# A change to a kernel

A Trainium2 kernel in raw Bass. Each change is traced through the code before it is run; then its result is given, and at the end why.

## The inputs

From the reference program:

~~~python
kernel_name = 'mk_sandwich_d1_jaxref_r4_c7c149'
~~~

The reference program's inputs, by name, type and shape:

~~~text
L0_attn_x: float32 [2, 4096, 256]
L0_attn_rms_w: float32 [256]
L0_attn_W_in: float32 [256, 1024]
L0_attn_conv_w: float32 [512, 1, 4]
L0_attn_conv_b: float32 [512]
L0_attn_W_x: float32 [512, 544]
L0_attn_W_dt: float32 [512, 512]
L0_attn_A_log: float32 [512, 16]
L0_attn_W_out: float32 [512, 256]
L0_ffn_router_w1: float32 [256, 128]
L0_ffn_router_w2: float32 [128, 16]
L0_ffn_w1: float32 [16, 256, 512]
L0_ffn_w2: float32 [16, 256, 512]
L0_ffn_w3: float32 [16, 512, 256]
~~~

## The kernel

This version passes the check below. Parts that the changes do not touch are left out, as marked.

~~~python
from contextlib import ExitStack
import concourse.bass as bass
from concourse import mybir
ALU = mybir.AluOpType
ACT = mybir.ActivationFunctionType
AX = mybir.AxisListType
F32 = mybir.dt.float32
U32 = mybir.dt.uint32
P = 128
T = 512
SUB = T // P
DM = 256
DI = 512
NS = 16
TAPS = 4
KC = DM // P
DC = DI // P
UNITS = 64
QUADS = UNITS // 4
EPS = 1e-5
# ... lines 21 to 23 left out
CAP = 64
FC = DFF // P
CW = DM + 4
AHEAD = 2
HALO = TAPS - 1
XW = T + HALO
# ... lines 30 to 55 stand in the diff
    if t == UNITS - 1:
        return t - 2
# ... lines 58 to 60 left out
def atleast(eng, sem, value):
    if isinstance(value, int) and value <= 0:
        return
    eng.wait_ge(sem, value)
def sandwich(nc, x, rms_w, W_in, conv_w, conv_b, W_x, W_dt, A_log, W_out, r_w1, r_w2, w1, w2, w3, out):
    B, S, _ = x.shape
    assert B == 2 and S % T == 0
    TILES = B * (S // T)
    xf = x.rearrange("b s d -> (b s) d")
    outf = out.rearrange("b s d -> (b s) d")
    hid_dram = nc.dram_tensor("hidden_scratch", [B * S, DM], F32, kind="Internal").ap()
    acc_dram = nc.dram_tensor("combine_scratch", [B * S, CW], F32, kind="Internal").ap()
    lg_dram = nc.dram_tensor("logits_scratch", [B * E, S], F32, kind="Internal").ap()
    bc_dram = nc.dram_tensor("bc_scratch", [2, 2, 4, 4, T], F32, kind="Internal").ap()
    tab_dram = nc.dram_tensor("token_table", [B * E * (P // (B * E)) * CAP, 1], U32, kind="Internal").ap()
    with ExitStack() as whole:
        def sem(name):
            return whole.enter_context(nc.semaphore(name))
        ident = whole.enter_context(nc.sbuf_tensor("ident", [P, P], F32))
# ... lines 80 to 83 left out
def scan_layers(nc, sem, TILES, S, ident, mhalf, xf, outf, rms_w, W_in, conv_w, conv_b, W_x, W_dt, A_log, W_out,
                r_w1, r_w2, hid_dram, acc_dram, lg_dram, bc_dram):
    with ExitStack() as ctx:
        def sb(name, shape, dt=F32):
            return ctx.enter_context(nc.sbuf_tensor(name, shape, dt))
        def ps(name, shape):
            return ctx.enter_context(nc.psum_tensor(name, shape, F32))
        pa = ps("pa", [P, 3, T])
        pb = ps("pb", [P, 2, T])
        py = ps("py", [P, T])
        pp = ps("pp", [P, T])
        po = ps("po", [P, T])
# ... lines 96 to 98 left out
        w_bc = sb("w_bc", [P, DC, 2 * NS])
        w_out = sb("w_out", [P, DC, DM])
        rw1 = sb("rw1", [P, KC, ROUTER])
        rw2 = sb("rw2", [P, E])
        cb = sb("cb", [P, DC])
        rms = sb("rms", [P, KC])
# ... lines 105 to 114 stand in the diff
        rs = sb("rs", [P, 2 * SUB])
        mean = sb("mean", [P, SUB])
        nm = sb("nm", [P, SUB])
        pad = sb("pad", [P, 1], U32)
        r1 = sb("r1", [P, 2, SUB])
# ... lines 120 to 126 stand in the diff
        c_rep = sb("c_rep", [P, 2, 4, T])
        bq = sb("bq", [P, 2, 4, T])
# ... lines 129 to 131 left out
        st2 = sb("st2", [P, SUB, 6])
        pad2 = sb("pad2", [P, 1], U32)
        mv2 = sb("mv2", [P, SUB, 2])
        var2 = sb("var2", [P, SUB])
# ... lines 136 to 146 stand in the diff
            sem("w_x_loaded"), sem("w_in_loaded"), sem("conv_loaded"), sem("w_dt_loaded"), sem("a_log_loaded"),
            sem("w_out_loaded"), sem("zeros_stored"))
        s_id, s_const, s_sel, s_zero, s_win, s_nega = (
# ... lines 150 to 154 left out
        s_bd, s_bp = sem("even_inputs_ready"), sem("odd_inputs_ready")
        s_hc, s_sum, s_gate = sem("hc_ready"), sem("y_summed"), sem("y_gated")
        d_x, s_st, s_pw, s_nm, s_xn = (sem("x_loaded"), sem("stats_step"), sem("rstd_ready"), sem("mean_scaled"),
                                       sem("x_normalised"))
# ... lines 159 to 168 stand in the diff
        s_z2, s_x1, d_x1, s_hid, d_hid = (sem("z_normalised"), sem("x1_ready"), sem("x1_stored"), sem("hid_ready"),
                                          sem("hid_stored"))
        s_ht, s_hte, s_rh, s_raw, s_rs, s_w2, s_lg, d_lg = (
            sem("ht_bank"), sem("ht_copied"), sem("router_hidden"), sem("router_copied"), sem("router_silu"),
            sem("logits_bank"), sem("logits_ready"), sem("logits_stored"))
        def rows(i, par):
            if isinstance(i, int):
                return par * S + (i // 2) * T
            return (i - par) * (T // 2) + par * S
# ... lines 178 to 187 left out
        with nc.Block() as block:
            @block.sync
            def _(sp):
                def settled(*values):
                    for value in values:
                        if not isinstance(value, int):
                            sp.compute_val(value)
# ... lines 195 to 210 stand in the diff
                        atleast(sp, s_hc, QUADS * (i - 1))
                        for r in range(4):
# ... lines 213 to 234 stand in the diff
                def post(t, j, par):
                    if t == POST["store_x1"]:
                        sp.wait_ge(s_x1, j + 1)
# ... lines 238 to 244 stand in the diff
                            sp.compute_val(col * 4)
                        sp.wait_ge(s_lg, j + 1)
                        sp.dma_start(lg_dram[par * E:(par + 1) * E, bass.ds(col, T)], ht[0:E, 1, :]).then_inc(d_lg, 16)
                def step(i, par, has_late, has_prev, has_cur, has_next, has_second):
                    for t in range(UNITS):
# ... lines 250 to 257 left out
                        if has_prev:
                            post(t, i - 1, 1 - par)
# ... lines 260 to 266 stand in the diff
                sp.dma_start(cwb, conv_w.rearrange("c o k -> (o c k)").unsqueeze(0).broadcast_to((P, DI * TAPS))).then_inc(d_conv, 16)
                sp.dma_start(cb[:], conv_b.rearrange("(c p) -> p c", p=P), allow_slow_non_contiguous=True).then_inc(d_conv, 16)
# ... lines 269 to 290 left out
            def _(pe):
                def sum_states(quad, i):
                    c, g = quad // 4, quad % 4
                    pe.wait_ge(s_hc, QUADS * i + quad + 1)
                    if g == 0:
                        atleast(pe, s_gate, DC * i + c)
                    for j in range(4):
                        mm = pe.matmul(py[32 * j:32 * j + 32, :], blk[:], h[:, quad % 4, j, :],
                                       start=(g == 0), stop=(g == 3), tile_position=(0, 32 * j))
# ... lines 300 to 306 stand in the diff
                            bank_free("turn", k)
                            for s in range(SUB):
                                mm = pe.transpose(pp[:, s * P:(s + 1) * P], xt[:, s, k * P:(k + 1) * P], ident[:])
                            mm.then_inc(s_pp, 1)
                    for m in range(DC):
                        for n, at in enumerate(PREP["pe_xs"][m]):
                            if t == at:
# ... lines 314 to 319 left out
                                if n == 3:
                                    mm.then_inc(s_pp, 1)
                        if t == PREP["pe_res"][m]:
                            bank_free("res", m)
                            for k in range(KC):
# ... lines 325 to 336 stand in the diff
                                if n == 0:
                                    bank_free("dt", c)
                                for k in (2 * n, 2 * n + 1):
                                    mm = pe.matmul(pp[:], w_dtx[:, k, c * P:(c + 1) * P], xs[:, k, :],
# ... lines 341 to 353 stand in the diff
                            if step == 0:
                                pe.wait_ge(s_gate, DC * j + DC)
                                atleast(pe, s_raw, j)
# ... lines 357 to 362 left out
                            if step % 4 == 3:
                                mm.then_inc(s_wo, 1)
                    for k, at in enumerate(POST["pe_ht"]):
                        if t == at:
                            pe.wait_ge(s_hid, j + 1)
# ... lines 368 to 373 stand in the diff
                                mm = pe.transpose(po[:, s * P:(s + 1) * P], hid[:, s, k * P:(k + 1) * P], ident[:])
                            mm.then_inc(s_ht, 1)
                    for k in range(KC):
                        if t == POST["pe_w1"][k]:
# ... lines 378 to 382 left out
                def logits(j, last):
                    pe.wait_ge(s_rs, j + 1)
                    if last:
                        pe.wait_ge(s_raw, j + 1)
                    else:
                        pe.wait_ge(s_z, 2 * (j + 1) + 2)
# ... lines 389 to 410 stand in the diff
                    if t == PREP["pe_xs"][0][0]:
                        pe.wait_ge(s_win, 2)
                    if t == PREP["pe_xs"][DC - 1][-1] + 1:
# ... lines 414 to 430 left out
                        for j in range(4):
                            for r in range(4):
                                mm = pe.matmul(py[32 * r:32 * r + 32, 16 * j:16 * j + 16], ident[:, 32 * j:32 * j + 32],
                                               a_nat[:].rearrange("p c (g r) -> p r c g", r=4)[:, r],
                                               start=True, stop=True, tile_position=(0, 32 * r))
# ... lines 436 to 442 stand in the diff
                pe.wait_ge(d_wout, 48)
                all_steps(pe, step)
# ... lines 445 to 450 stand in the diff
                            ins = act.activation(xt[:, s, :], xt[:, s, :], ACT.Identity, scale=rs[:, SUB + s:SUB + s + 1],
                                                 bias=nm[:, s:s + 1])
                        ins.then_inc(s_xn, 1)
                def prep(t, i, par):
                    def filled(name, k=0):
                        act.wait_ge(s_pp, NU * i + use(name, k) + 1)
                        return pp[:]
                    for k in range(KC):
                        if t == PREP["act_turn"][k]:
# ... lines 460 to 470 stand in the diff
                            full = filled("xs", m)
                            atleast(act, s_u, DC * i)
                            act.activation(xs[:, m, :], full, ACT.Identity, bias=cb[:, m:m + 1]).then_inc(s_free, 1)
                        if t == PREP["act_res"][m]:
                            full = filled("res", m)
# ... lines 476 to 492 stand in the diff
                    for c in range(DC):
                        if t == PREP["abs"][c]:
                            full = filled("dt", c)
                            atleast(act, d_rep[c], REP_DMAS * i)
                            act.activation(du[:, c, 1, :], full, ACT.Abs).then_inc(s_abs, 1)
                        if t == PREP["exp"][c]:
                            act.wait_ge(s_abs, DC * i + c + 1)
# ... lines 500 to 513 stand in the diff
                            ins = act.activation(z[:, s, :], z[:, s, :], ACT.Identity, scale=rs2[:, s:s + 1],
                                                 bias=nm2[:, s:s + 1])
                        ins.then_inc(s_z2, 1)
                    if t == POST["hid"]:
# ... lines 518 to 523 stand in the diff
                        ins.then_inc(s_hid, 1)
                    for k, at in enumerate(POST["act_ht"]):
                        if t == at:
                            act.wait_ge(s_ht, 2 * j + k + 1)
                            if k == 0:
                                atleast(act, d_lg, 16 * j)
                                atleast(act, s_w2, j)
                            act.copy(ht[:, k, :], po[:]).then_inc(s_hte, 1)
                    if t == POST["raw"]:
                        act.wait_ge(s_rh, j + 1)
                        act.copy(ht[:, 0, :], po[:]).then_inc(s_raw, 1)
                    if t == POST["silu"]:
                        act.wait_ge(s_raw, j + 1)
                        act.activation(ht[:, 0, :], ht[:, 0, :], ACT.Silu).then_inc(s_rs, 1)
                    if t == POST["act_lg"]:
                        act.wait_ge(s_w2, j + 1)
                        act.copy(ht[0:E, 1, :], po[0:E, :]).then_inc(s_lg, 1)
# ... lines 541 to 547 left out
                def step(i, par, has_late, has_prev, has_cur, has_next, has_second):
                    for t in range(UNITS):
# ... lines 550 to 553 left out
                        if has_cur:
                            prep(UNITS + t, i, par)
                        if has_next:
                            prep(t, i + 1, 1 - par)
# ... lines 558 to 573 stand in the diff
                            act.wait_ge(s_wxt, 1 + j)
                            act.copy(wxt[:, j, :], pa[:, j % 2, :]).then_inc(s_wxc, 1)
# ... lines 576 to 588 left out
            def _(v):
                def head(t, i):
                    if t == 0:
# ... lines 592 to 594 left out
                        ins.then_inc(s_st, 1)
                    if t == 1:
                        v.wait_ge(s_st, 3 * i + 1)
                        v.memset(pad[:], 0)
# ... lines 599 to 610 stand in the diff
                        if t == PREP["o1"][c]:
                            v.wait_ge(s_sp, n + 1)
                            v.scalar_tensor_tensor(out=du[:, c, 0, :], in0=pp[:], scalar=0.0, in1=du[:, c, 1, :],
                                                   op0=ALU.max, op1=ALU.add).then_inc(s_free, 1)
# ... lines 615 to 625 stand in the diff
                            ins = v.bn_stats(st2[:, s, :], src[:, s, :])
                        ins.then_inc(s_dp, 1)
                    if at == 1:
                        v.wait_ge(s_dp, 6 * j + base + 1)
                        v.memset(pad2[:], 0)
# ... lines 631 to 641 stand in the diff
                            v.wait_ge(s_wo, 2 * j + half + 1)
                            if half == 0:
                                v.wait_ge(d_xo, 16 * (j + 1))
                                v.wait_ge(s_r1, j + 1)
                                atleast(v, d_x1, 16 * j)
                                atleast(v, s_hid, j)
                            for s in (2 * half, 2 * half + 1):
                                ins = v.scalar_tensor_tensor(out=z[:, s, :], in0=xo[:, s, :], scalar=r1[:, par, s:s + 1],
# ... lines 650 to 656 stand in the diff
                            stats(z, 0, j, k)
                        if t == POST["stats"][1] + k:
                            if k == 0:
                                v.wait_ge(s_x1, j + 1)
                            stats(z, 3, j, k)
                def inputs(quad, i):
# ... lines 663 to 681 stand in the diff
                    v.tensor_tensor_scan(h[:, quad % 4, t % 4, :], pa[:, decay_bank(t), :], bq[:, quad % 2, t % 4, :],
                                         carry[:, par, t:t + 1], ALU.mult, ALU.add).then_inc(s_scan, 1)
                def save(quad, i, par):
                    v.wait_ge(s_scan, UNITS * i + 4 * quad + 4)
# ... lines 686 to 691 left out
                def step(i, par, has_late, has_prev, has_cur, has_next, has_second):
                    for t in range(UNITS):
                        if has_cur:
                            scan(t, i, par)
                        if t == 0 and has_prev:
# ... lines 697 to 706 stand in the diff
                        if has_next:
# ... lines 708 to 713 left out
                        if t % 16 == GATED_AT and t > 16 and has_cur:
                            gated(t // 16 - 1, i, par)
# ... lines 716 to 721 stand in the diff
                v.memset(zeros[:], 0.0).then_inc(s_zero, 1)
                v.memset(carry[:], 0.0).then_inc(s_const, 1)
# ... lines 724 to 730 left out
                for k in range(KC):
                    for tap in range(TAPS):
                        ins = v.tensor_tensor(w_c[:, k, tap, :], w_c[:, k, HALO, :], taps[:, tap], ALU.mult)
                ins.then_inc(s_win, 1)
                for k in range(KC):
                    ins = v.tensor_scalar(w_res[:, k, :], w_res[:, k, :], rms[:, k:k + 1], None, ALU.mult)
# ... lines 737 to 745 stand in the diff
                    prep(t - UNITS, 1, 1)
                    head(t - HEAD_AT, 1)
                v.wait_ge(s_const, 3)
# ... lines 749 to 751 left out
            def _(pool):
                def head(t, i):
                    if t == 3:
# ... lines 755 to 757 left out
                        pool.tensor_tensor(rs[:], var[:], mhalf[:], ALU.pow).then_inc(s_pw, 1)
                        pool.wait_ge(s_pw, i + 1)
                        pool.tensor_tensor(nm[:], mean[:], rs[:, SUB:], ALU.mult).then_inc(s_nm, 1)
# ... lines 761 to 767 stand in the diff
                    for n, at in enumerate(POST["pow"]):
                        if t == at:
                            pool.wait_ge(s_dp, 6 * j + 3 * n + 3)
                            if n == 0:
                                atleast(pool, s_hid, j)
                            else:
                                pool.wait_ge(s_z2, j + 1)
                            pool.tensor_tensor(rs2[:], var2[:], mhalf[:, 0:SUB], ALU.pow).then_inc(s_pw2, 1)
                            pool.wait_ge(s_pw2, 2 * j + n + 1)
# ... lines 777 to 783 stand in the diff
                        pool.wait_ge(d_rep[c], REP_DMAS * (i + 1))
                    if quad == 1:
                        pool.wait_ge(d_brep, BC_DMAS * (i + 1))
                    atleast(pool, s_scan, UNITS * i + 4 * quad - 4)
                    pool.tensor_tensor(bq[:, 1], rep[:, c % 2, :, 1, :],
                                       b_rep[:, g // 2, :].unsqueeze(1).broadcast_to((P, 4, T)), ALU.mult).then_inc(s_bp, 1)
                def states(quad, i, par):
                    if quad == 0:
                        pool.wait_ge(d_crep, BC_DMAS * (i + 1))
                    pool.wait_ge(s_carry, QUADS * i + quad + 1)
                    pool.tensor_tensor(h[:, quad % 4], h[:, quad % 4],
# ... lines 795 to 801 stand in the diff
                        elif t % 4 == 0 and t > 0 and has_cur:
                            states(t // 4 - 1, i, par)
                        if has_late:
# ... lines 805 to 826 left out
def experts(nc, sem, B, S, ident, mhalf, outf, w1, w2, w3, hid_dram, acc_dram, lg_dram, tab_dram):
# ... lines 828 to 831 left out
    RING = 8
    GROUP = 4
    TAKEN = -3.0e38
    with ExitStack() as ctx:
        def sb(name, shape, dt=F32):
            return ctx.enter_context(nc.sbuf_tensor(name, shape, dt))
        def ps(name, shape):
            return ctx.enter_context(nc.psum_tensor(name, shape, F32))
# ... lines 840 to 848 left out
        second = sb("second", [P, 1])
# ... lines 850 to 886 left out
        d_lg, s_k, s_ka, s_kt = sem("lg_loaded"), sem("selection_step"), sem("selection_exp"), sem("selection_spread")
# ... lines 888 to 1185 left out
~~~

## The check

Each version is built for the chip and then run in the instruction-level simulator with its race detector on. The run must end, and the outputs must be finite and agree with the reference within bounds. A version can fail by a data race, a semaphore race, a deadlock, NaN or inf, wrong values, a read of memory that it has not written, or a refusal by the build. The simulator fills memory that was never written with NaN and refuses most reads of bytes that still belong to an earlier tile.

## Change 1, to the kernel above

~~~diff
--- before.py
+++ after.py
@@ -30,26 +30,31 @@
 REP_DMAS = 16 * 16
 BC_DMAS = 4 * 16
 PREP = dict(
-    pe_turn=(-12, -11), act_turn=(-12, -11), halo=-10,
-    pe_xs=((-10, -9, -8, -7), (-6, -5, -4, -3), (0, 1, 2, 3), (4, 5, 6, 7)), act_xs=(-6, -2, 4, 8), silu=9,
-    pe_bc=11, act_bc=12, store_bc=13, load_c=14, load_b=60, sel=(55, 56),
-    pe_dt=((13, 14), (18, 19), (23, 24), (36, 37)), abs=(15, 20, 25, 38), exp=(16, 21, 26, 39), o1=(17, 22, 27, 40),
-    pe_res=(27, 29, 31, 33), act_res=(29, 31, 33, 35), keep_r=24,
-    ln=41, s=(42, 44, 46, 48), o2=(43, 45, 47, 49), o3=(44, 46, 48, 50), u=(45, 47, 49, 51), rep=(51, 63, 79, 95))
+    pe_turn=(-21, -19), act_turn=(-20, -18), halo=-17,
+    pe_xs=((-17, -16, -15, -14), (-12, -11, -10, -9), (-7, -6, -5, -4), (-2, -1, 0, 1)), act_xs=(-12, -7, -2, 3), silu_x=4,
+    pe_bc=(6, 7), act_bc=9, store_bc=10, load_c=11, load_b=60, sel=(58, 55, 111, 115),
+    pe_dt=((10, 11), (16, 17), (22, 23), (36, 37)), abs=(13, 18, 25, 39), exp=(14, 19, 26, 40), o1=(15, 21, 27, 41),
+    pe_res=(28, 30, 32, 34), act_res=(30, 32, 34, 36), silu_g=84, keep_r=24,
+    ln=44, s=(47, 49, 51, 53), o2=(48, 50, 52, 54), o3=(49, 51, 53, 55), u=(50, 52, 54, 56), rep=(52, 63, 79, 95))
 FIRST_SLOT = PREP["pe_turn"][0]
 POST = dict(
     load=-13, pe_out=(9, 10, 11, 12, 15, 16, 19, 20), dve_z=(13, 21), stats=(23, 34), pow=(26, 37), z2=29, x1=31,
-    store_x1=34, hid=40, store_hid=42, pe_ht=(44, 46), act_ht=(45, 47), pe_w1=(49, 50), raw=51, silu=73, pe_w2=85,
-    act_lg=86, store_lg=87)
+    store_x1=34, hid=57, store_hid=59, pe_ht=(60, 62), act_ht=(61, 63), pe_w1=(65, 66), raw=68, silu=84, pe_w2=86,
+    act_lg=88, store_lg=89)
 HEAD_AT = 30
 SUM_AFTER = 10
 GATED_AT = 8
+VECTOR_QUADS = (0, 2, 4, 6, 8, 10, 12, 13, 14, 15)
+POOL_QUADS = (1, 3, 5, 7, 9, 11)
+NV, NP = len(VECTOR_QUADS), len(POOL_QUADS)
+SPREADS = ((0, 0, 0, 15), (2, 1, 2, 14), (1, 0, 13, 12), (3, 0, 15, 13))
 USES = ([("turn", k) for k in range(KC)] + [("xs", m) for m in range(DC)] + [("bc", 0)] + [("dt", c) for c in range(3)]
         + [("res", m) for m in range(DC)] + [("dt", 3)])
 NU = len(USES)
-NFREE = NU + DC
 def use(name, k=0):
     return USES.index((name, k))
+def made_by(quads, quad):
+    return sum(q < quad for q in quads)
 def decay_bank(t):
     return 1 if t == UNITS - 1 else t % 3
 def bank_before(t):
@@ -105,10 +110,12 @@
         a_nat = sb("a_nat", [P, DC, NS])
         neg_a = sb("neg_a", [P, UNITS])
         blk = sb("blk", [P, 32])
-        sel_b = sb("sel_b", [2 * NS, 2, P])
+        sel_b = sb("sel_b", [4 * NS, 4, P])
         zeros = sb("zeros", [P, CW])
         xt = sb("xt", [P, SUB, DM])
-        mid = sb("mid", [P, KC * XW + SUB * DM])
+        xnt = sb("xnt", [P, KC, XW])
+        xo = sb("xo", [P, SUB, DM])
+        eps = sb("eps", [P, 2])
         st = sb("st", [P, SUB, 6])
         mv = sb("mv", [P, SUB, 2])
         var = sb("var", [P, 2 * SUB])
@@ -120,7 +127,7 @@
         halo = sb("halo", [P, 2, KC, HALO])
         xs = sb("xs", [P, DC, T])
         gate = sb("gate", [P, 2, DC, T])
-        bc = sb("bc", [2 * NS, T])
+        bc = sb("bc", [4 * NS, T])
         du = sb("du", [P, DC, 2, T])
         rep = sb("rep", [P, 2, 4, 2, T])
         b_rep = sb("b_rep", [P, 2, T])
@@ -136,11 +143,10 @@
         mean2 = sb("mean2", [P, SUB])
         rs2 = sb("rs2", [P, SUB])
         nm2 = sb("nm2", [P, SUB])
-        hid = sb("hid", [P, SUB, DM])
-        ht = sb("ht", [P, KC, T])
-        xnt = mid[:, 0:KC * XW].rearrange("p (k t) -> p k t", k=KC)
-        xo = mid[:, KC * XW:].rearrange("p (s d) -> p s d", s=SUB)
-        logs = mid[:, 0:DC * T].rearrange("p (c t) -> p c t", c=DC)
+        late = sb("late", [P, DC * T])
+        hid = late[:, 0:SUB * DM].rearrange("p (s d) -> p s d", s=SUB)
+        ht = late[:, SUB * DM:].rearrange("p (k t) -> p k t", k=KC)
+        logs = late[:].rearrange("p (c t) -> p c t", c=DC)
         wxs, wxt, wdt = h[:, 0], h[:, 1], h[:, 2]
         cwb = h[:, 3].rearrange("p q t -> p (q t)")
         d_wx, d_win, d_conv, d_wdt, d_alog, d_wout, d_zero = (
@@ -159,10 +165,11 @@
         s_r1, s_halo = sem("r1_kept"), sem("halo_kept")
         s_pp, s_free = sem("prep_bank_full"), sem("prep_bank_free")
         s_xs, s_sg = sem("xs_ready"), sem("gate_ready")
-        d_bcs, d_crep, d_brep, s_brep = sem("bc_stored"), sem("c_loaded"), sem("b_loaded"), sem("b_spread")
+        d_bcs, d_crep, d_brep, s_brep = (sem("bc_stored"), sem("c_loaded"), sem("b_loaded"),
+                                         [sem(f"b_spread_{n}") for n in range(len(SPREADS))])
         s_abs, s_sp, s_o1, s_ln, s_s, s_o2 = (sem("softplus_abs"), sem("softplus_exp"), sem("softplus_head"),
                                               sem("softplus_ln"), sem("softplus_sum"), sem("softplus_rest"))
-        s_u = sem("u_ready")
+        s_dt, s_u = sem("dt_ready"), sem("u_ready")
         d_rep = [sem(f"rep_loaded_{c}") for c in range(DC)]
         d_xo, s_wo, s_z, s_dp, s_pw2, s_nm2 = (sem("xo_loaded"), sem("out_product"), sem("z_ready"), sem("post_step"),
                                                sem("post_rstd"), sem("post_mean_scaled"))
@@ -195,16 +202,13 @@
                 def load_x(i, par):
                     atleast(sp, s_pp, NU * (i - 1) + KC)
                     sp.dma_start(xt[:], xf[bass.ds(rows(i, par), T), :].rearrange("(s p) d -> p s d", p=P)).then_inc(d_x, 16)
-                def load_xo(i, par, next_tile):
-                    settled(DC * (i + 2), i)
-                    if next_tile:
-                        sp.wait_ge(s_o2, DC * (i + 2))
+                def load_xo(i, par):
                     atleast(sp, s_x1, i)
-                    sp.dma_start(xo, xf[bass.ds(rows(i, par), T), :].rearrange("(s p) d -> p s d", p=P)).then_inc(d_xo, 16)
+                    sp.dma_start(xo[:], xf[bass.ds(rows(i, par), T), :].rearrange("(s p) d -> p s d", p=P)).then_inc(d_xo, 16)
                 def prep(t, i, par):
                     if t == PREP["store_bc"]:
-                        sp.wait_ge(s_free, NFREE * i + use("bc") + 1)
-                        sp.dma_start(bc_dram[par].rearrange("w g r t -> (w g r) t"), bc[:]).then_inc(d_bcs, 16)
+                        sp.wait_ge(s_free, NU * i + use("bc") + 1)
+                        sp.dma_start(bc_dram[par].rearrange("w g r t -> (w g r) t"), bc[32 * par:32 * par + 32, :]).then_inc(d_bcs, 16)
                     if t == PREP["load_c"]:
                         settled(16 * (i + 1), QUADS * (i - 1))
                         sp.wait_ge(d_bcs, 16 * (i + 1))
@@ -213,22 +217,22 @@
                             sp.dma_start(c_rep[32 * r:32 * r + 32, par],
                                          bc_dram[par, 1, :, r, :].unsqueeze(0).broadcast_to((32, 4, T))).then_inc(d_crep, 16)
                     if t == PREP["load_b"]:
-                        atleast(sp, s_bp, 8 * i)
+                        atleast(sp, s_bp, NP * i)
                         for r in range(4):
                             sp.dma_start(b_rep[32 * r:32 * r + 32],
                                          bc_dram[par, 0, 1::2, r, :].unsqueeze(0).broadcast_to((32, 2, T))).then_inc(d_brep, 16)
                     for c in range(DC):
                         if t == PREP["rep"][c]:
                             ready = DC * i + c + 1
-                            used, made = ((UNITS * (i - 1) + 16 * (c + 2) + 16, 8 * (i - 1) + 2 * (c + 2) + 2) if c < 2 else
-                                          (UNITS * i + 16 * (c - 2) + 16, 8 * i + 2 * (c - 2) + 2))
-                            filled = NFREE * i + NU + c + 1
-                            settled(ready, filled, used, made)
-                            sp.wait_ge(s_free, filled)
+                            tile, quad = (i - 1, 4 * (c + 2) + 4) if c < 2 else (i, 4 * (c - 2) + 4)
+                            used, even, odd = (UNITS * tile + 4 * quad, NV * tile + made_by(VECTOR_QUADS, quad),
+                                               NP * tile + made_by(POOL_QUADS, quad))
+                            settled(ready, used, even, odd)
+                            sp.wait_ge(s_dt, ready)
                             sp.wait_ge(s_u, ready)
                             atleast(sp, s_exp, used)
-                            atleast(sp, s_bd, made)
-                            atleast(sp, s_bp, made)
+                            atleast(sp, s_bd, even)
+                            atleast(sp, s_bp, odd)
                             for r in range(4):
                                 for j in range(4):
                                     sp.dma_start(rep[32 * r:32 * r + 32, c % 2, j], du[32 * j:32 * j + 32, c]).then_inc(d_rep[c], 16)
@@ -238,7 +242,7 @@
                         sp.dma_start(outf[bass.ds(rows(j, par), T), :].rearrange("(s p) d -> p s d", p=P), z[:]).then_inc(d_x1, 16)
                     if t == POST["store_hid"]:
                         sp.wait_ge(s_hid, j + 1)
-                        sp.dma_start(hid_dram[bass.ds(rows(j, par), T), :].rearrange("(s p) d -> p s d", p=P), hid[:]).then_inc(d_hid, 16)
+                        sp.dma_start(hid_dram[bass.ds(rows(j, par), T), :].rearrange("(s p) d -> p s d", p=P), hid).then_inc(d_hid, 16)
                     if t == POST["store_lg"]:
                         col = (j // 2) * T if isinstance(j, int) else (j - par) * (T // 2)
                         if not isinstance(j, int):
@@ -260,7 +264,7 @@
                         if has_second and t == 2:
                             load_x(i + 2, par)
                         if has_cur and t == UNITS + POST["load"]:
-                            load_xo(i, par, has_next)
+                            load_xo(i, par)
                 load_x(0, 0)
                 sp.dma_start(rms[:], rms_w.rearrange("(c p) -> p c", p=P), allow_slow_non_contiguous=True).then_inc(d_win, 16)
                 sp.dma_start(w_c[:, :, HALO, :], W_in[:, 0:DI].rearrange("(c p) j -> p c j", p=P)).then_inc(d_win, 16)
@@ -300,7 +304,7 @@
                     mm.then_inc(s_sum, 1)
                 def prep(t, i, par):
                     def bank_free(name, k=0):
-                        atleast(pe, s_free, NFREE * i + use(name, k))
+                        atleast(pe, s_free, NU * i + use(name, k))
                     for k in range(KC):
                         if t == PREP["pe_turn"][k]:
                             pe.wait_ge(s_xn, i + 1)
@@ -325,12 +329,16 @@
                                 mm = pe.matmul(pp[:], w_res[:, k, m * P:(m + 1) * P], xnt[:, k, HALO:],
                                                start=(k == 0), stop=(k == KC - 1))
                             mm.then_inc(s_pp, 1)
-                    if t == PREP["pe_bc"]:
-                        pe.wait_ge(s_xs, i + 1)
-                        bank_free("bc")
-                        for k in range(DC):
-                            mm = pe.matmul(pp[0:2 * NS, :], w_bc[:, k, :], xs[:, k, :], start=(k == 0), stop=(k == DC - 1))
-                        mm.then_inc(s_pp, 1)
+                    for n, at in enumerate(PREP["pe_bc"]):
+                        if t == at:
+                            if n == 0:
+                                pe.wait_ge(s_xs, i + 1)
+                                bank_free("bc")
+                            for k in (2 * n, 2 * n + 1):
+                                mm = pe.matmul(pp[32 * par:32 * par + 32, :], w_bc[:, k, :], xs[:, k, :], start=(k == 0),
+                                               stop=(k == DC - 1), tile_position=(0, 32 * par))
+                            if n == 1:
+                                mm.then_inc(s_pp, 1)
                     for c in range(DC):
                         for n, at in enumerate(PREP["pe_dt"][c]):
                             if t == at:
@@ -341,13 +349,14 @@
                                                    start=(k == 0), stop=(k == DC - 1))
                                 if n == 1:
                                     mm.then_inc(s_pp, 1)
-                    for k in range(2):
-                        if t == PREP["sel"][k]:
-                            if k == 0:
-                                atleast(pe, s_bd, 8 * i)
-                                pe.wait_ge(s_free, NFREE * i + use("bc") + 1)
-                            pe.matmul(pb[:, k, :], sel_b[:, k, :], bc[:], start=True, stop=True).then_inc(s_brep, 1)
-                def post(t, j, par):
+                    for n, (g, bank, quad, before) in enumerate(SPREADS):
+                        if t == PREP["sel"][n]:
+                            pe.wait_ge(s_free, NU * i + use("bc") + 1)
+                            atleast(pe, s_bd, NV * (i - 1 if before > quad else i) + made_by(VECTOR_QUADS, before + 1))
+                            b = 32 * par
+                            pe.matmul(pb[:, bank, :], sel_b[b:b + 32, g, :], bc[b:b + 32, :], start=True, stop=True,
+                                      tile_position=(b, 0)).then_inc(s_brep[n], 1)
+                def post(t, j, par, second):
                     for step in range(8):
                         if t == POST["pe_out"][step]:
                             half = step // 4
@@ -368,6 +377,8 @@
                             if k == 0:
                                 pe.wait_ge(s_z, 2 * j + 2)
                                 atleast(pe, s_lg, j)
+                                if second:
+                                    pe.wait_ge(s_dt, DC * (j + 3))
                             else:
                                 pe.wait_ge(s_hte, 2 * j + 1)
                             for s in range(SUB):
@@ -389,22 +400,24 @@
                     pe.matmul(po[0:E, :], rw2[:], ht[:, 0, :], start=True, stop=True).then_inc(s_w2, 1)
                 def step(i, par, has_late, has_prev, has_cur, has_next, has_second):
                     for t in range(UNITS):
-                        if has_late and t == POST["pe_w2"] - UNITS:
-                            logits(i - 2, not has_prev)
+                        if t % 4 == SUM_AFTER % 4:
+                            quad = (t - SUM_AFTER) // 4
+                            if quad < 0 and has_prev:
+                                sum_states(QUADS + quad, i - 1)
+                            elif quad >= 0 and has_cur:
+                                sum_states(quad, i)
+                        if has_late:
+                            post(UNITS + t, i - 2, par, has_cur)
+                            if t == POST["pe_w2"] - UNITS:
+                                logits(i - 2, not has_prev)
                         if has_cur:
                             prep(UNITS + t, i, par)
                         if has_next:
                             prep(t, i + 1, 1 - par)
                         if has_second:
                             prep(t - UNITS, i + 2, par)
-                        if t % 4 == SUM_AFTER % 4:
-                            quad = (t - SUM_AFTER) // 4
-                            if quad < 0 and has_prev:
-                                sum_states(QUADS + quad, i - 1)
-                            elif quad >= 0 and has_cur:
-                                sum_states(quad, i)
                         if has_prev:
-                            post(t, i - 1, 1 - par)
+                            post(t, i - 1, 1 - par, has_next)
                 pe.wait_ge(s_id, 3)
                 pe.wait_ge(s_win, 1)
                 for t in range(FIRST_SLOT, UNITS):
@@ -436,7 +449,7 @@
                         mm.then_inc(s_arow, 1)
                         pe.wait_ge(s_sel, 1)
                         pe.wait_ge(s_wpc, DC)
-                    if t == PREP["sel"][0]:
+                    if t == PREP["sel"][1]:
                         pe.wait_ge(s_sel, 2)
                     prep(t, 0, 0)
                     prep(t - UNITS, 1, 1)
@@ -445,6 +458,12 @@
             @block.scalar
             def _(act):
                 def head(t, i):
+                    if t == 2:
+                        act.wait_ge(s_st, 3 * i + 2)
+                        atleast(act, s_nm, i)
+                        act.activation(mean[:], mv[:, :, 0], ACT.Identity, scale=-1.0)
+                        act.activation(var[:, 0:SUB], mv[:, :, 1], ACT.Identity, bias=eps[:, 0:1])
+                        act.activation(var[:, SUB:], mv[:, :, 1], ACT.Identity, scale=1.0 + EPS, bias=eps[:, 1:2]).then_inc(s_st, 1)
                     if t == 8:
                         act.wait_ge(s_nm, i + 1)
                         for s in range(SUB):
@@ -460,11 +479,10 @@
                             full = filled("turn", k)
                             if k == 0:
                                 atleast(act, s_halo, i - 1)
-                                atleast(act, s_o2, DC * i)
                                 act.copy(xnt[:, :, 0:HALO], halo[:, par])
                             act.copy(xnt[:, k, HALO:], full).then_inc(s_free, 1)
                     if t == PREP["halo"]:
-                        act.wait_ge(s_free, NFREE * i + KC)
+                        act.wait_ge(s_free, NU * i + KC)
                         act.copy(halo[:, par], xnt[:, :, T:]).then_inc(s_halo, 1)
                     for m in range(DC):
                         if t == PREP["act_xs"][m]:
@@ -476,17 +494,18 @@
                             if m == 0:
                                 atleast(act, s_wo, 2 * (i - 1))
                             act.copy(gate[:, par, m, :], full).then_inc(s_free, 1)
-                    if t == PREP["silu"]:
-                        act.wait_ge(s_free, NFREE * i + use("xs", DC - 1) + 1)
+                    if t == PREP["silu_x"]:
+                        act.wait_ge(s_free, NU * i + use("xs", DC - 1) + 1)
                         act.activation(xs[:], xs[:], ACT.Silu).then_inc(s_xs, 1)
-                    if t == PREP["silu"] + UNITS:
-                        act.wait_ge(s_free, NFREE * i + use("res", DC - 1) + 1)
+                    if t == PREP["silu_g"]:
+                        act.wait_ge(s_free, NU * i + use("res", DC - 1) + 1)
                         act.activation(gate[:, par], gate[:, par], ACT.Silu).then_inc(s_sg, 1)
                     if t == PREP["act_bc"]:
                         act.wait_ge(s_pp, NU * i + use("bc") + 1)
                         atleast(act, d_bcs, 16 * i)
-                        atleast(act, s_brep, 2 * i)
-                        act.copy(bc[:], pp[0:2 * NS, :]).then_inc(s_free, 1)
+                        for n in range(len(SPREADS)):
+                            atleast(act, s_brep[n], i - 1)
+                        act.copy(bc[32 * par:32 * par + 32, :], pp[32 * par:32 * par + 32, :]).then_inc(s_free, 1)
                     if t == PREP["keep_r"]:
                         atleast(act, s_z, 2 * (i - 1))
                         act.copy(r1[:, par, :], rs[:, 0:SUB]).then_inc(s_r1, 1)
@@ -500,14 +519,24 @@
                             act.activation(du[:, c, 1, :], du[:, c, 1, :], ACT.Exp, scale=-1.0).then_inc(s_sp, 1)
                     if t == PREP["ln"]:
                         act.wait_ge(s_sp, DC * i + DC)
-                        act.wait_ge(s_pp, NU * i + NU)
-                        atleast(act, s_x1, i - 1)
+                        atleast(act, d_hid, 16 * (i - 2))
+                        atleast(act, s_ht, 2 * (i - 2))
+                        atleast(act, d_lg, 16 * (i - 2))
                         act.activation(logs, du[:, :, 1, :], ACT.Ln, bias=1.0).then_inc(s_ln, 1)
                     for c in range(DC):
                         if t == PREP["s"][c]:
-                            act.wait_ge(s_free, NFREE * i + NU + c)
-                            act.activation(pp[:], du[:, c, 1, :], ACT.Identity, bias=1.0).then_inc(s_s, 1)
-                def post(t, j, par):
+                            if c == 0:
+                                atleast(act, s_z, 2 * (i - 1))
+                                atleast(act, s_lg, i - 2)
+                            atleast(act, s_dt, DC * i + c)
+                            act.activation(po[:], du[:, c, 1, :], ACT.Identity, bias=1.0).then_inc(s_s, 1)
+                def post(t, j, par, second):
+                    for n in range(2):
+                        if t == POST["stats"][n] + 2:
+                            act.wait_ge(s_dp, 6 * j + 3 * n + 2)
+                            atleast(act, s_nm2, 2 * j + n)
+                            act.activation(mean2[:], mv2[:, :, 0], ACT.Identity, scale=-1.0)
+                            act.activation(var2[:], mv2[:, :, 1], ACT.Identity, bias=eps[:, 0:1]).then_inc(s_dp, 1)
                     if t == POST["z2"]:
                         act.wait_ge(s_nm2, 2 * j + 1)
                         for s in range(SUB):
@@ -518,6 +547,8 @@
                         act.wait_ge(s_nm2, 2 * j + 2)
                         atleast(act, d_hid, 16 * j)
                         atleast(act, s_ht, 2 * j)
+                        if second:
+                            act.wait_ge(s_o2, DC * (j + 3))
                         for s in range(SUB):
                             ins = act.activation(hid[:, s, :], z[:, s, :], ACT.Identity, scale=rs2[:, s:s + 1],
                                                  bias=nm2[:, s:s + 1])
@@ -558,16 +589,17 @@
                         if has_second:
                             prep(t - UNITS, i + 2, par)
                         if has_late:
-                            post(UNITS + t, i - 2, par)
+                            post(UNITS + t, i - 2, par, has_cur)
                         if has_second:
                             head(t - HEAD_AT, i + 2)
                         if has_prev:
-                            post(t, i - 1, 1 - par)
+                            post(t, i - 1, 1 - par, has_next)
+                act.wait_ge(s_const, 2)
                 for t in range(UNITS - HEAD_AT):
                     head(t, 0)
                 act.wait_ge(d_conv, 32)
                 for t in range(FIRST_SLOT, UNITS):
-                    if t == PREP["silu"] + 1:
+                    if t == PREP["silu_x"] + 1:
                         act.wait_ge(d_alog, 16)
                         act.activation(a_nat[:], a_nat[:], ACT.Exp).then_inc(s_nega, 1)
                         for j in range(DC):
@@ -599,12 +631,6 @@
                         for s in range(SUB):
                             ins = v.bn_aggr(mv[:, s, :], st[:, s, :])
                         ins.then_inc(s_st, 1)
-                    if t == 2:
-                        v.wait_ge(s_st, 3 * i + 2)
-                        atleast(v, s_nm, i)
-                        v.tensor_scalar(mean[:], mv[:, :, 0], -1.0, None, ALU.mult)
-                        v.tensor_scalar(var[:, 0:SUB], mv[:, :, 1], EPS, None, ALU.add)
-                        v.tensor_scalar(var[:, SUB:], mv[:, :, 1], 1.0 + EPS, EPS * EPS, ALU.mult, ALU.add).then_inc(s_st, 1)
                 def prep(t, i, par):
                     for c in range(DC):
                         n = DC * i + c
@@ -615,11 +641,11 @@
                         if t == PREP["o2"][c]:
                             v.wait_ge(s_s, n + 1)
                             v.wait_ge(s_ln, i + 1)
-                            v.scalar_tensor_tensor(out=pp[:], in0=pp[:], scalar=-1.0, in1=logs[:, c, :],
+                            v.scalar_tensor_tensor(out=po[:], in0=po[:], scalar=-1.0, in1=logs[:, c, :],
                                                    op0=ALU.add, op1=ALU.subtract).then_inc(s_o2, 1)
                         if t == PREP["o3"][c]:
                             v.wait_ge(s_o2, n + 1)
-                            v.tensor_tensor(du[:, c, 0, :], du[:, c, 0, :], pp[:], ALU.subtract).then_inc(s_free, 1)
+                            v.tensor_tensor(du[:, c, 0, :], du[:, c, 0, :], po[:], ALU.subtract).then_inc(s_dt, 1)
                 def stats(src, base, j, at):
                     if at == 0:
                         for s in range(SUB):
@@ -631,11 +657,6 @@
                         for s in range(SUB):
                             ins = v.bn_aggr(mv2[:, s, :], st2[:, s, :])
                         ins.then_inc(s_dp, 1)
-                    if at == 2:
-                        v.wait_ge(s_dp, 6 * j + base + 2)
-                        atleast(v, s_nm2, 2 * j + base // 3)
-                        v.tensor_scalar(mean2[:], mv2[:, :, 0], -1.0, None, ALU.mult)
-                        v.tensor_scalar(var2[:], mv2[:, :, 1], EPS, None, ALU.add).then_inc(s_dp, 1)
                 def post(t, j, par):
                     for half, at in enumerate(POST["dve_z"]):
                         if t == at:
@@ -650,7 +671,7 @@
                                                              in1=po[:, (s % 2) * DM:(s % 2 + 1) * DM], op0=ALU.mult,
                                                              op1=ALU.add)
                             ins.then_inc(s_z, 1)
-                    for k in range(3):
+                    for k in range(2):
                         if t == POST["stats"][0] + k:
                             if k == 0:
                                 v.wait_ge(s_z, 2 * j + 2)
@@ -663,19 +684,22 @@
                     c, g = quad // 4, quad % 4
                     if g == 0:
                         v.wait_ge(d_rep[c], REP_DMAS * (i + 1))
-                    if quad == 0:
-                        v.wait_ge(s_brep, 2 * (i + 1))
+                    for n, (group, bank, first, _) in enumerate(SPREADS):
+                        if group == g:
+                            pb_bank = bank
+                            if quad == first:
+                                v.wait_ge(s_brep[n], i + 1)
                     atleast(v, s_scan, UNITS * i + 4 * quad - 4)
-                    v.tensor_tensor(bq[:, 0], rep[:, c % 2, :, 1, :], pb[:, g // 2, :].unsqueeze(1).broadcast_to((P, 4, T)),
-                                    ALU.mult).then_inc(s_bd, 1)
+                    v.tensor_tensor(bq[:, quad % 2], rep[:, c % 2, :, 1, :],
+                                    pb[:, pb_bank, :].unsqueeze(1).broadcast_to((P, 4, T)), ALU.mult).then_inc(s_bd, 1)
                 def scan(t, i, par):
                     quad = t // 4
                     v.wait_ge(s_exp, UNITS * i + t + 1)
                     if t % 4 == 0:
-                        if quad % 2 == 0:
-                            v.wait_ge(s_bd, 8 * i + quad // 2 + 1)
+                        if quad in VECTOR_QUADS:
+                            v.wait_ge(s_bd, NV * i + made_by(VECTOR_QUADS, quad) + 1)
                         else:
-                            v.wait_ge(s_bp, 8 * i + quad // 2 + 1)
+                            v.wait_ge(s_bp, NP * i + made_by(POOL_QUADS, quad) + 1)
                         atleast(v, s_sum, QUADS * i + quad - 3)
                     if t == 0:
                         atleast(v, s_carry, QUADS * (i - 1))
@@ -697,10 +721,11 @@
                             save(QUADS - 1, i - 1, 1 - par)
                         elif t % 4 == 0 and t > 0 and has_cur:
                             save(t // 4 - 1, i, par)
-                        if t % 8 == 5:
-                            if t + 3 < UNITS and has_cur:
-                                inputs(t // 4 + 1, i)
-                            elif t + 3 == UNITS and has_next:
+                        if t % 4 == 1:
+                            quad = t // 4 + 1
+                            if quad < QUADS and has_cur and quad in VECTOR_QUADS:
+                                inputs(quad, i)
+                            elif quad == QUADS and has_next:
                                 inputs(0, i + 1)
                         if has_cur:
                             prep(UNITS + t, i, par)
@@ -716,6 +741,8 @@
                         if has_prev:
                             post(t, i - 1, 1 - par)
                 v.memset(mhalf[:], -0.5).then_inc(s_const, 1)
+                v.memset(eps[:, 0:1], EPS)
+                v.memset(eps[:, 1:2], EPS * EPS)
                 v.memset(halo[:], 0.0).then_inc(s_const, 1)
                 for t in range(UNITS - HEAD_AT):
                     head(t, 0)
@@ -737,9 +764,11 @@
                 ins.then_inc(s_win, 1)
                 v.wait_ge(s_id, 3)
                 v.tensor_reduce(blk[:], ident[:].rearrange("p (k r) -> p r k", r=32), AX.X, ALU.add).then_inc(s_sel, 1)
-                for k in range(2):
-                    ins = v.tensor_copy(sel_b[:, k, :].rearrange("p (r d) -> p r d", r=4),
-                                        ident[0:2 * NS, 8 * k:8 * k + 4].unsqueeze(2).broadcast_to((2 * NS, 4, 32)))
+                for g in range(4):
+                    for b in range(2):
+                        ins = v.tensor_copy(sel_b[32 * b:32 * b + 32, g, :].rearrange("p (r d) -> p r d", r=4),
+                                            ident[32 * b:32 * b + 32, 32 * b + 4 * g:32 * b + 4 * g + 4].unsqueeze(2)
+                                            .broadcast_to((2 * NS, 4, 32)))
                 ins.then_inc(s_sel, 1)
                 for t in range(FIRST_SLOT, UNITS):
                     prep(t, 0, 0)
@@ -761,7 +790,7 @@
                 def prep(t, i, par):
                     for c in range(DC):
                         if t == PREP["u"][c]:
-                            pool.wait_ge(s_free, NFREE * i + NU + c + 1)
+                            pool.wait_ge(s_dt, DC * i + c + 1)
                             pool.wait_ge(s_xs, i + 1)
                             pool.tensor_tensor(du[:, c, 1, :], du[:, c, 0, :], xs[:, c, :], ALU.mult).then_inc(s_u, 1)
                 def post(t, j, par):
@@ -777,7 +806,7 @@
                             pool.tensor_tensor(nm2[:], mean2[:], rs2[:], ALU.mult).then_inc(s_nm2, 1)
                     if t == POST["x1"]:
                         pool.wait_ge(s_z2, j + 1)
-                        pool.tensor_tensor(z[:], z[:], xo, ALU.add).then_inc(s_x1, 1)
+                        pool.tensor_tensor(z[:], z[:], xo[:], ALU.add).then_inc(s_x1, 1)
                 def inputs(quad, i):
                     c, g = quad // 4, quad % 4
                     if g == 1:
@@ -795,7 +824,7 @@
                                        c_rep[:, par, quad % 4, :].unsqueeze(1).broadcast_to((P, 4, T)), ALU.mult).then_inc(s_hc, 1)
                 def step(i, par, has_late, has_prev, has_cur, has_next, has_second):
                     for t in range(UNITS):
-                        if t % 8 == 0 and has_cur:
+                        if t % 8 == 0 and t // 4 + 1 in POOL_QUADS and has_cur:
                             inputs(t // 4 + 1, i)
                         if t == 0 and has_prev:
                             states(QUADS - 1, i - 1, 1 - par)
~~~

### Trace

1. The hunks, in order.
- PREP and POST slots move; `VECTOR_QUADS`, `POOL_QUADS`, `SPREADS` and `made_by` appear; `NFREE` goes, so `s_free` counts NU = 15 a tile.
- `sel_b` becomes [64, 4, P], `bc` [64, T]; `mid` splits into `xnt` and `xo`; `eps` is added; `hid`, `ht` and `logs` share `late`.
- `s_brep` becomes four semaphores; `s_dt` is added.
- SP: `load_xo`, `store_bc` rows, `load_b`, and the `rep` counts.
- PE: `pe_bc` in two parts, four spreads into `pb`, a new wait in `post`, `sum_states` earlier in a slot and a late `post` call added.
- ACT: negated mean and variance bias, softplus `s` into `po`, two silu slots, new `ln` and `hid` waits.
- Vector: `o2`/`o3` on `po`, ten input quads, `eps` memsets, `sel_b` built in two halves. Pool: six quads, `s_dt` wait.

2. Space. `mid` held 2*515+1024 = 2054 floats; `xnt` and `xo` hold the same. `hid` and `ht` were 1024+1024 floats; `late` is 2048. `sel_b` grows by 256 floats and `eps` by 2. Growth is about 1 KiB.

3. Do the spreads replace a `pb` bank too soon? Vector quads use g = 0,2,0,2,0,2,0,1,2,3. Spread 0 waits for NV*(i-1)+10, all of the previous tile. Spread 1 waits for NV*(i-1)+9, through quad 14, the last reader of bank 1. Spread 2 waits for NV*i+7, through quad 12. Spread 3 waits for NV*i+8, through quad 13. Their slots 58, 55, 47 and 51 follow the makers at 57, 53, 45 and 49, and precede readers at 61, slot 5 of the next step, 49 and 57. Both order and progress hold.

4. Is `bc` overwritten while a spread reads it? ACT writes rows 32*par after `s_brep[n] >= i-1` for all n, meaning tile i-2 of the same parity has been spread. The store is covered by `d_bcs >= 16*i`. The operands start at partition 0 or 32, agreeing with the row and column tiles that the Trainium skill's TensorE page ties to start partitions.

5. Is `eps` written before ACT reads it? Both memsets precede the halo memset on Vector. ACT has `act.wait_ge(s_const, 2)` before `head(t, 0)`, and the second increment belongs to that halo memset. Vector is a strict FIFO, and the write lies at least one operation back. This closes.

6. Is `late` safe? `ln` for tile i is at 44 in step i-1, and waits for `d_hid`, `s_ht` and `d_lg` of tiles through i-3. The store of tile i-3's logits is at 89, slot 25 of that same step i-1, so it precedes. `hid` of tile j at 57 waits `s_o2 >= DC*(j+3)`; that is tile j+2, whose `o2[3]` is at 54. `ht` waits, through PE's first transpose at 60, for `s_dt >= DC*(j+3)`, reached at 55. Both point backward in slots.

7. Is `po` shared safely? The first `s` waits for `s_z >= 2*(i-1)` and `s_lg >= i-2`, reached at slots 21 and 24 of the step. Later chunks wait `s_dt >= DC*i+c`, so `o3` of c-1 has read the bank. PE's next `pe_ht` is held by the `s_dt` wait of step 6.

8. The moved `act_xs` meets the softplus chain of the preceding tile. The unchanged lines are `full = filled("xs", m)`, then `atleast(act, s_u, DC * i)`, then the activation that writes `xs[:, m, :]`. For tile i this asks for every `u` of tiles 0 to i-1. New slot: `act_xs[0] = -12`, reached as `prep(t - UNITS, i + 2, par)` at t = 52. Does ACT issue everything that `s_u` needs before slot 52?

9. The chain for c = 3 of the preceding tile, followed backward:
- Pool at `u[3]` = 56: `pool.wait_ge(s_dt, DC * i + c + 1)`, then the product with `then_inc(s_u, 1)`, the only printed increment of `s_u`.
- Vector at `o3[3]` = 55: `v.wait_ge(s_o2, n + 1)`, then `then_inc(s_dt, 1)`.
- Vector at `o2[3]` = 54: `v.wait_ge(s_s, n + 1)`.
- ACT at `s[3]` = 53: `act.activation(po[:], du[:, c, 1, :], ACT.Identity, bias=1.0).then_inc(s_s, 1)`.
The last producer sits on ACT at slot 53, one slot after the wait.

10. Numbers for step i = 0, when a third tile exists. At t = 52 `prep(52, 1, 1)` is issued, and `s` has no 52, so `s_s` is at most 4+3 = 7. Then `prep(-12, 2, 0)` waits for `s_u >= 8`. The eighth `s_u` needs the eighth `s_dt`, the eighth `s_o2` and the eighth `s_s`, which ACT would issue at t = 53. ACT's sequence is in order, so it never arrives. In the old table `act_xs[0]` was -6, slot 58, after `s[3]` = 48 and `u[3]` = 51; the order was forward then.

11. Does this begin earlier, in the prologue? The printed PE and Vector prologues run `prep(t, 0, 0)` with `prep(t - UNITS, 1, 1)` for t to 63. ACT's corresponding calls are among the lines left out. If they match, tile 1 waits for `s_u >= 4` at t = 52 with only three `s_s` possible. The printed step has the same cycle for any later tile, so the conclusion does not rest on those lines.

12. Could `filled("xs", 0)` or another path release it? It only adds a wait on `s_pp`. `atleast` skips only integer values of zero or less, and 8 is not. No other engine raises `s_s`, and SP's `rep` only reads `s_u`.

13. Remaining: `rep` at 52 waits for `made_by` counts before quad 12, which are 6 even and 6 odd; these are exact. `pe_bc` writes `pp` in slots 6 and 7 with no other `pp` user between (`pe_xs` ends at 1, `pe_dt` starts at 10).

14. The buffer and count changes close. The cycle ACT (`s_u` wait at 52), Pool, Vector, ACT (`s[3]` at 53) occurs on every schedule and stops the run before any output can be compared. The forecast is a deadlock.

Verdict before the run: it deadlocks (chance of passing: 4 in 100).

### Result

The version deadlocked.

~~~text
DeadlockException: Deadlock detected!
simulate(): machine quiescent with 31 timeline(s) still parked — deadlock:
  Core 0: PL waits for DVE, DVE waits for ACT, ACT waits for PL.
  The program has branches, so an instruction said to be still to come may never run.
  Core 0: PL is stuck at I-6746 (EventSemaphore, just before kernel.py:795): dt_ready (Sem150) is 3 and must be >= 4. DVE I-4464 (TensorTensor, kernel.py:648) would add 1, but comes 2 instructions after I-4461, where DVE is stuck; 20 more instructions would add to it.
  Core 0: DVE is stuck at I-4
~~~

## Trying a fix

Steps 8 to 11 found this: PL's dt_ready is 3 and needs 4, tile 0's last chunk. DVE's number is cut. Writing `xs[:, m, :]` needs only the preceding tile's u of chunk m, so the count must stop there; the new slots stay.

~~~diff
--- before.py
+++ after.py
@@ -488,5 +488,5 @@
                         if t == PREP["act_xs"][m]:
                             full = filled("xs", m)
-                            atleast(act, s_u, DC * i)
+                            atleast(act, s_u, DC * (i - 1) + m + 1)
                             act.activation(xs[:, m, :], full, ACT.Identity, bias=cb[:, m:m + 1]).then_inc(s_free, 1)
                         if t == PREP["act_res"][m]:
~~~

The four waits at slots 52, 57, 62 and 3 now need u products at 50, 52, 54 and 56, so every edge points backward. Pool raises `s_u` in chunk order, and PE's reads of the old `xs` precede the counted `s_pp`. For tile 0 all values are at most zero. The risk is a race in left-out code that reads `xs` or in the many moved slots, which the deadlock hid; the printed counts agree. Chance of passing: 82 in 100.

The patched version passed the check.

The pass confirms that the narrower `s_u` count breaks the cycle with every moved slot kept; the feared race in left-out code did not show, though the patched version was not run on a chip. The patch cures the fault. It adds no order and gives up no part of the change: on `s_u`, each copy waits no further than the `u` product that read its own chunk. The slot of the first copy in `act_xs`, now ahead of `s[3]`, is another place to mend, untested here.

## Why change 1 failed

A wait may count only increments whose producers can run without anything that stands behind the wait in its own queue. The rule comes from the code plus the Trainium skill's PSUM page, which makes the ScalarE queue strict FIFO. Before the change the same broad count was harmless: the copy stood at slot 58, after `s[3]` = 48 and `u[3]` = 51. A chip would hang as well.

The trace in hindsight. The forecast was right. Steps 8 to 10 decided it: the wait at slot 52, the chain back through Pool and Vector, and `s[3]` at slot 53 on the same engine. Recounting gives the same numbers: 4+3 = 7 `s_s` against a need of 8 for tile 2, and three against four for tile 1.

Step 11 leaned on left-out lines, ACT's prologue calls, and said so. The result bears it out: the stop came at tile 0's last chunk, so the cycle likely closed already in the prologue. The passes given to `pb`, `bc`, `late` and `po` were untouched by that stop; the patched version leaves their waits and slots alone, and it passed.

To carry over. When a slot table moves a consumer across iterations, take each wait's full count back through the other engines and check that its last producer on the waiting engine is issued earlier; here a count for all four chunks was asked one slot before ACT's `s[3]`, which the fourth product needs.
